# A change to a kernel

A Trainium2 kernel in raw Bass. Each change is traced through the code before it is run; then its result is given, and at the end why.

## The inputs

From the reference program:

~~~python
kernel_name = 'mk_lm_tower_d1_tok_ids1024_r4_05e1aa'
~~~

The reference program's inputs, by name, type and shape:

~~~text
x: int32 [64, 128]
L0_tok_tok_emb: float32 [50257, 256]
L0_tok_pos_emb: float32 [5000, 256]
L0_tok_W_in: float32 [4, 1024, 256]
L0_tok_conv_w: float32 [4, 512, 1, 4]
L0_tok_conv_b: float32 [4, 512]
L0_tok_W_B: float32 [4, 64, 512]
L0_tok_W_C: float32 [4, 512, 64]
L0_tok_D_vec: float32 [4, 512]
L0_tok_W_out: float32 [4, 256, 512]
L0_tok_ln_g: float32 [4, 256]
L0_tok_ln_b: float32 [4, 256]
L0_attn_Wq: float32 [256, 256]
L0_attn_Wk: float32 [256, 256]
L0_attn_Wv: float32 [256, 256]
L0_attn_Wo: float32 [256, 256]
L0_attn_bo: float32 [256]
L0_attn_planes_T: float32 [16, 32]
L0_attn_protos_T: float32 [4, 16]
L0_attn_logit_temp: float32 []
L0_ffn_weight_fp8: float32 [256, 256]
L0_ffn_bias: float32 [256]
L0_ffn_input_scale: float32 [1]
L0_ffn_weight_scale: float32 [1]
~~~

## The kernel

This version passes the check below. Parts that the changes do not touch are left out, as marked.

~~~python
from contextlib import ExitStack
import concourse.bass as bass
from concourse import mybir
ALU = mybir.AluOpType
ACT = mybir.ActivationFunctionType
F32 = mybir.dt.float32
F32R = mybir.dt.float32r
I32 = mybir.dt.int32
U32 = mybir.dt.uint32
AX = mybir.AxisListType
P = 128
DECAY, INP = 0.95, 0.05
# ... lines 13 to 15 left out
def after(step, k):
    return not isinstance(step, int) or step >= k
def tower_block(nc, t, x_res, ident, dims):
    SEQS, T, D, INNER, N, LAYERS = dims
    KC = D // P
    MC = INNER // P
    GT = 4 * T
    G = SEQS * T // GT
    TS = GT // P
    SLOTS = 8
    with ExitStack() as ctx:
        def sb(name, shape, dt=F32):
            return ctx.enter_context(nc.sbuf_tensor(name, shape, dt))
        def ps(name, shape, dt=F32):
            return ctx.enter_context(nc.psum_tensor(name, shape, dt))
        def sem(name):
            return ctx.enter_context(nc.semaphore(name))
        idx = sb("idx", [P, SEQS], I32)
        pos = sb("pos", [P, D])
        decay = sb("decay", [P, GT])
        half_neg = sb("half_neg", [P, TS])
        par_all = sb("par_all", [P, LAYERS, PAR])
        par = sb("par", [P, PAR])
        win_raw = sb("win_raw", [P, KC, 2 * INNER])
# ... lines 40 to 42 left out
        win_h = sb("win_h", [P, KC, 2 * INNER], F32R)
        win_l = sb("win_l", [P, KC, 2 * INNER], F32R)
# ... lines 45 to 49 left out
        xh = [sb(f"xh{i}", [P, KC, GT], F32R) for i in range(2)]
        xl = [sb(f"xl{i}", [P, KC, GT], F32R) for i in range(2)]
# ... lines 52 to 117 left out
        def alive(g):
            return not isinstance(g, int) or 0 <= g < G
        with nc.Block() as block:
            @block.sync
            def _(sp):
# ... lines 123 to 125 left out
                def load_weights(layer):
                    for raw, name in ((win_raw, "win"), (wb_raw, "wb"), (wo_raw, "wo")):
                        sp.dma_start(raw[:], t[name][layer]).then_inc(raw_loaded, 16)
                    for half in range(2):
                        sp.dma_start(wc_raw[half * N:(half + 1) * N, :], t["wc"][layer]).then_inc(raw_loaded, 16)
# ... lines 131 to 135 left out
            def _(pool):
                nc.gpsimd.memset(half_neg[:], -0.5).then_inc(consts_made, 1)
                nc.gpsimd.memset(ident[:], 0.0).then_inc(ident_zeroed, 1)
                pool.wait_ge(ident_zeroed, 1)
                nc.gpsimd.affine_select(out=ident[:], in_=ident[:], compare_op=ALU.not_equal, fill=1.0, base=0,
                                        pattern=[[-1, P]], channel_multiplier=1).then_inc(consts_made, 1)
                pool.wait_ge(consts_loaded, 48)
                for n in range(SEQS):
# ... lines 144 to 148 left out
                def split_x(g, par_, s):
                    pool.wait_ge(x_high, s + 1)
                    nc.gpsimd.tensor_tensor(xl[par_][:], x_res[:, :, bass.ds(g * GT, GT)],
                                            xh[par_][:].bitcast(F32), ALU.subtract).then_inc(x_low, 1)
                def u_lows(g, q, s, ms):
                    for m in ms:
                        pool.wait_ge(u_full, 4 * s + m + 1)
                        if after(g, 1) and m == ms[0]:
                            pool.wait_ge(bu_done, s)
                        nc.gpsimd.tensor_tensor(ul[:, m, :], u[q][m][:], uh[:, m, :].bitcast(F32),
                                                ALU.subtract).then_inc(u_low, 1)
                with pool.Fori(0, LAYERS) as layer:
                    split_x(0, 0, layer * G)
                    def body(i, q):
# ... lines 163 to 165 left out
                        if alive(i - 1):
                            for m in range(MC):
                                pool.wait_ge(y_high, 4 * (s - 1) + m + 1)
                                nc.gpsimd.tensor_tensor(yl[:, m, :], u[1 - q][m][:], yh[:, m, :].bitcast(F32),
                                                        ALU.subtract).then_inc(y_low, 1)
# ... lines 171 to 174 left out
                        if alive(i - 1):
                            for t_ in range(TS // 2):
                                pool.wait_ge(z_var, 2 * (s - 1) + t_ + 1)
                                nc.gpsimd.tensor_tensor(zrstd[:, 2 * t_:2 * t_ + 2], zvar[:, 2 * t_:2 * t_ + 2],
                                                        half_neg[:, 0:2], ALU.pow).then_inc(z_rstd, 1)
                    pipeline(pool, body)
            @block.scalar
            def _(act):
                with act.Fori(0, SEQS // 4) as r:
                    for q in range(2):
                        act.wait_ge(emb_turned, 2 * r + q + 1)
                        nc.scalar.activation(x_res[:, :, bass.ds((2 * r + q) * 2 * T, 2 * T)],
                                             proj[q][:].rearrange("p (k t) -> p k t", k=KC),
                                             ACT.Copy).then_inc(x_ready, 1)
                with act.Fori(0, LAYERS) as layer:
                    act.wait_ge(raw_loaded, 80 * (layer + 1))
                    nc.scalar.activation(win_h[:], win_raw[:], ACT.Copy).then_inc(w_high, 1)
                    nc.scalar.activation(wb_hl[:, :, 0:N], wb_raw[:], ACT.Copy).then_inc(w_high, 1)
                    nc.scalar.activation(wc_h[:], wc_raw[:], ACT.Copy, scale=INP).then_inc(w_high, 1)
                    nc.scalar.activation(wo_h[:], wo_raw[:], ACT.Copy).then_inc(w_high, 1)
                    act.wait_ge(par_ready, layer + 1)
                    def body(i, q):
# ... lines 197 to 205 left out
                        def silu(m):
                            act.wait_ge(conv_tap, 12 * s + 3 * m + 3)
                            if after(i, 1) and m == 0:
# ... lines 209 to 213 left out
                        if alive(i - 1):
                            for m in range(MC):
                                act.wait_ge(y_full, 4 * (s - 1) + m + 1)
                                nc.scalar.activation(yh[:, m, :], u[1 - q][m][:], ACT.Copy).then_inc(y_high, 1)
# ... lines 218 to 234 left out
            def _(dve):
# ... lines 236 to 238 left out
                nc.vector.tensor_copy(ident_r[:], ident[:]).then_inc(consts_made, 1)
                dve.wait_ge(consts_loaded, 48)
                dve.wait_ge(consts_made, 5)
                with dve.Fori(0, SEQS // SLOTS) as r:
                    for j in range(SLOTS):
                        dve.wait_ge(gathered[j], 16 * r + 16)
                        nc.vector.tensor_tensor(emb[:, j, :], emb[:, j, :], pos[:], ALU.add).then_inc(pos_added, 1)
# ... lines 246 to 248 left out
                with dve.Fori(0, LAYERS) as layer:
# ... lines 250 to 253 left out
                    nc.vector.tensor_tensor(win_l[:], win_raw[:], win_h[:].bitcast(F32), ALU.subtract).then_inc(w_split, 1)
                    dve.wait_ge(w_high, 4 * layer + 4)
                    nc.vector.tensor_tensor(wb_hl[:, :, N:2 * N], wb_raw[:], wb_hl[:, :, 0:N].bitcast(F32),
                                            ALU.subtract).then_inc(w_split, 1)
                    nc.vector.scalar_tensor_tensor(wc_l[:], wc_raw[:], INP, wc_h[:].bitcast(F32), ALU.mult,
                                                   ALU.subtract).then_inc(w_split, 1)
                    nc.vector.tensor_tensor(wo_l[:], wo_raw[:], wo_h[:].bitcast(F32), ALU.subtract).then_inc(w_split, 1)
                    dve.wait_ge(par_ready, layer + 1)
                    def body(i, q):
                        s = layer * G + i
                        def conv(m):
# ... lines 265 to 267 left out
                            for n in range(1, 4):
                                if n > 1:
                                    dve.wait_ge(conv_tap, 12 * s + 3 * m + n - 1)
                                nc.vector.scalar_tensor_tensor(
                                    dst[:, :, n:T], src[:, :, 0:T - n], par[:, 4 * m + 3 - n:4 * m + 4 - n],
                                    dst[:, :, n:T], ALU.mult, ALU.add).then_inc(conv_tap, 1)
                        if alive(i):
                            conv(0), conv(1)
                        if alive(i - 1):
                            for m in range(MC):
                                dve.wait_ge(hc_done, 4 * (s - 1) + m + 1)
                                nc.vector.scalar_tensor_tensor(u[1 - q][m][:], u[1 - q][m][:], par[:, 20 + m:21 + m],
                                                               proj[m][:], ALU.mult, ALU.add).then_inc(y_taken, 1)
# ... lines 281 to 289 left out
                        if alive(i - 1):
                            for k in range(TS):
# ... lines 292 to 296 left out
                                if k % 2:
                                    dve.wait_ge(z_mv, 4 * (s - 1) + k + 1)
                                    nc.vector.tensor_scalar(zvar[:, k - 1:k + 1], zmv[:, k - 1:k + 1, 1], EPS, None,
                                                            ALU.add).then_inc(z_var, 1)
                        if alive(i):
                            dve.wait_ge(bu_done, s + 1)
                            nc.vector.tensor_tensor_scan(hs[:], decay[:], bu[:], 0.0, ALU.mult, ALU.add
# ... lines 304 to 307 left out
                            nc.vector.tensor_tensor(hs_l[:], hs[:], hs_h[:].bitcast(F32), ALU.subtract
                                                    ).then_inc(hs_low, 1)
                        if alive(i - 1):
                            if after(i - 1, 1):
                                dve.wait_ge(z_turned, 2 * (s - 1))
                            for k in range(TS):
                                dve.wait_ge(z_rstd, 2 * (s - 1) + k // 2 + 1)
                                nc.vector.tensor_scalar(zn[:, k, :], z[k // 2][:, k % 2, :], zmv[:, k, 0:1],
                                                        zrstd[:, k:k + 1], ALU.subtract, ALU.mult
# ... lines 317 to 319 left out
            def _(pe):
                pe.wait_ge(consts_made, 5)
                def turn_rows(r):
                    for j in range(SLOTS):
                        pair = j // 2
                        pe.wait_ge(pos_added, r * SLOTS + j + 1)
                        if j % 2 == 0 and (after(r, 1) or pair >= 2):
                            pe.wait_ge(x_ready, (SLOTS // 2) * r + pair - 1)
                        for k in range(KC):
                            last = nc.tensor.transpose(
                                proj[pair % 2][:, k * 2 * T + (j % 2) * T:k * 2 * T + (j % 2) * T + T],
                                emb[:, j, k * P:(k + 1) * P], ident[:])
# ... lines 332 to 334 left out
                with pe.Fori(1, SEQS // SLOTS) as r:
                    turn_rows(r)
                with pe.Fori(0, LAYERS) as layer:
                    def body(i, q):
                        s = layer * G + i
                        def in_unit(m, is_gate):
                            bank = proj[2 * (m % 2) + is_gate]
                            if m < 2:
                                if after(i, 1):
# ... lines 344 to 347 left out
                            elif after(i, 1):
                                pe.wait_ge(y_taken, 4 * (s - 1) + 2 * (m - 2) + is_gate + 1)
                            elif is_gate:
# ... lines 351 to 355 left out
                            for w, x in ((win_h, xh), (win_h, xl), (win_l, xh)):
                                for k in range(KC):
# ... lines 358 to 381 left out
                        def turn_back(k):
# ... lines 383 to 385 left out
                            elif after(i - 2, 1):
                                pe.wait_ge(x_ready, 2 * G + 2 * (s - 2))
                            for j in range(TS):
                                last = nc.tensor.transpose(zt[:, j * P:(j + 1) * P], zn[:, j, k * P:(k + 1) * P],
                                                           ident[:])
# ... lines 391 to 393 left out
                        if alive(i - 1):
                            if after(i - 1, 1):
                                pe.wait_ge(z_normed, 4 * (s - 1))
                            for j in range(TS):
                                for k in range(KC):
# ... lines 399 to 416 left out
                        if alive(i):
                            if after(i, 1):
# ... lines 419 to 426 left out
def attention_block(nc, t, x_res, ident, out, dims):
    SEQS, T, D, HEADS, TABLES, BITS = dims
    HD = D // HEADS
    R = 1 << BITS
    S = TABLES * R
    KC = D // P
    HC = 4
    HQ = HEADS // HC
    W = P // HQ
    UNROLL = 4
    with ExitStack() as ctx:
        def sb(name, shape, dt=F32):
            return ctx.enter_context(nc.sbuf_tensor(name, shape, dt))
        def two(name, shape, dt=F32):
            return [sb(f"{name}{i}", shape, dt) for i in range(2)]
        def ps(name, shape, dt=F32):
            return ctx.enter_context(nc.psum_tensor(name, shape, dt))
        def sem(name):
            return ctx.enter_context(nc.semaphore(name))
        e2 = two("e2", [P, HQ, HC, S])
        raw, wkv_raw = (tile[:, 0:2].rearrange("p (k a) c s -> p k (a c s)", k=KC) for tile in e2)
        wq_h, wq_l = sb("wq_h", [P, KC, HEADS * W], F32R), sb("wq_l", [P, KC, HEADS * W], F32R)
        wkv_h, wkv_l = sb("wkv_h", [P, KC, HEADS * W], F32R), sb("wkv_l", [P, KC, HEADS * W], F32R)
        wp_h, wp_l = sb("wp_h", [P, KC, HEADS * W], F32R), sb("wp_l", [P, KC, HEADS * W], F32R)
        protos = sb("protos", [P, HQ * S])
        planes = sb("planes", [P, P // HD * W])
        wo_h, wo_l = sb("awo_h", [P, HC, D], F32R), sb("awo_l", [P, HC, D], F32R)
        wf_h, wf_l = sb("wf_h", [P, KC, D], F32R), sb("wf_l", [P, KC, D], F32R)
# ... lines 455 to 457 left out
        half_neg = sb("ahalf_neg", [P, 1])
        xs = two("xs", [P, KC, T])
        stat, mv, var, rstd = sb("stat", [P, 6]), sb("mv", [P, 2]), sb("var", [P, 1]), sb("rstd", [P, 1])
        nt = two("nt", [P, D])
        nh, nl = sb("nh", [P, KC, 2, T], F32R), sb("nl", [P, KC, 2, T], F32R)
        th = sb("th", [P, 2, HC, T])
        qp = sb("qp", [P, UNROLL, HC, T])
        kv = sb("kv", [P, UNROLL, HEADS * W])
        lmax = sb("lmax", [P, HC, HQ * TABLES])
        e = two("e", [P, HC, HQ * S])
        lsum = sb("lsum", [P, HC, HQ * TABLES])
        lrec = two("lrec", [P, HC, HQ * TABLES])
        bkt = sb("bkt", [P, HC, S])
        bkv = two("bkv", [P, HEADS * W])
        nmx = sb("nmx", [P, HQ, HC])
        ssum = sb("ssum", [P, HQ, HC])
        srec = sb("srec", [P, HQ, HC])
        pe_t = sb("pe_t", [P, HQ, HC, T])
        wo_raw = pe_t[:, 0:2].rearrange("p a c t -> p (a c t)").rearrange("p (c d) -> p c d", d=D)
        oh, ol = sb("oh", [P, HC, T], F32R), sb("ol", [P, HC, T], F32R)
        wk_rows = pe_t[:, 2:3].rearrange("p a c t -> p (a c t)").rearrange("p (k d) -> p k d", d=D)
        wf_raw = pe_t[:, 3:4].rearrange("p a c t -> p (a c t)").rearrange("p (k d) -> p k d", d=D)
        xb = two("xb", [P, KC, T])
        h = sb("h", [P, D])
        hb = sb("hb", [P, D])
        stat2, mv2, var2, rstd2 = sb("stat2", [P, 6]), sb("mv2", [P, 2]), sb("var2", [P, 1]), sb("rstd2", [P, 1])
        v = sb("v", [P, D])
        ulp = sb("ulp", [P, D])
        qv = sb("qv", [P, D])
        qt = sb("qt", [P, KC, T], F32R)
        res = two("res", [P, D])
        big = [ps(f"big{i}", [P, 512]) for i in range(4)]
        rows_bank, even_bank, odd_bank, back_bank = (
            ps(name, [P, 512]) for name in ("rows_bank", "even_bank", "odd_bank", "back_bank"))
        names = """loaded zeroed made scales blocks raw_high w_done wp_in
            xs_copied x_turned stat_in mv_in var_in rstd_in n_in n_turned n_high n_low
            proj_done th_in q_done qp_in kv_done kv_in logits_in lmax_in shifted e_in lsum_in lrec_in p_in
            bucket_in bkt_in bkv_turned bkv_in s_in smax_in es_in srec_in share_in
            es_turned et_in o_in o_high o_low
            xb_copied y_in h_in hb_in stat2_in mv2_in var2_in rstd2_in quant q_turned qt_in f_in res_in""".split()
        sg = {n: sem("a_" + n) for n in names}
        out_sent = [sem(f"out_sent{i}") for i in range(2)]
# ... lines 500 to 511 stand in the diff
            def _(sp):
                sp.dma_start(raw[:], t["wq"]).then_inc(sg["loaded"], 16)
                sp.dma_start(wkv_raw[:], t["wkv"]).then_inc(sg["loaded"], 16)
                sp.dma_start(wk_rows[:], t["wk_rows"]).then_inc(sg["loaded"], 16)
# ... lines 516 to 520 left out
                    sp.dma_start(scal[:, c:c + 1], t[name].partition_broadcast(P)).then_inc(sg["loaded"], 16)
                sp.wait_ge(sg["zeroed"], 2)
                for j in range(P // HD):
                    sp.dma_start(planes[j * HD:(j + 1) * HD, j * W:(j + 1) * W], t["planes"]).then_inc(sg["blocks"], 16)
                for j in range(HQ * TABLES):
# ... lines 526 to 532 stand in the diff
                                     ).then_inc(out_sent[q], 16)
                pipeline(sp, body)
                for q in range(2):
                    sp.wait_ge(out_sent[q], 16 * (SEQS // 2))
            @block.gpsimd
            def _(pool):
                nc.gpsimd.memset(planes[:], 0.0).then_inc(sg["zeroed"], 1)
                nc.gpsimd.memset(protos[:], 0.0).then_inc(sg["zeroed"], 1)
                nc.gpsimd.memset(half_neg[:], -0.5).then_inc(sg["made"], 1)
                pool.wait_ge(sg["made"], 1)
                pool.wait_ge(sg["loaded"], 160)
                def copy_rows(b, q):
                    if after(b, 2):
                        pool.wait_ge(sg["x_turned"], b - 1)
                    nc.gpsimd.tensor_copy(xs[q][:], x_res[:, :, bass.ds(b * T, T)]).then_inc(sg["xs_copied"], 1)
                copy_rows(0, 0)
                def body(i, u):
                    q = u % 2
                    if alive(i - 2):
                        pool.wait_ge(sg["srec_in"], i - 1)
                        for j in range(HQ):
# ... lines 554 to 562 stand in the diff
                        rv = lrec[q][:, c, :].unsqueeze(2).broadcast_to([P, HQ * TABLES, R])
# ... lines 564 to 576 stand in the diff
                        nc.gpsimd.tensor_tensor(hb[:], h[:], bias[:], ALU.add).then_inc(sg["hb_in"], 1)
                    if alive(i):
                        table_share(2), table_share(3)
                    if alive(i - 2):
# ... lines 581 to 588 stand in the diff
                act.wait_ge(sg["loaded"], 160)
                nc.scalar.activation(scal[:, 3:4], scal[:, 0:1], ACT.Exp).then_inc(sg["raw_high"], 1)
                nc.scalar.activation(wq_h[:], raw[:], ACT.Identity, scale=HD ** -0.5).then_inc(sg["raw_high"], 1)
                nc.scalar.activation(wkv_h[:], wkv_raw[:], ACT.Copy).then_inc(sg["raw_high"], 1)
                nc.scalar.activation(wo_h[:], wo_raw[:], ACT.Copy).then_inc(sg["raw_high"], 1)
                act.wait_ge(sg["w_done"], 1)
                nc.scalar.activation(wf_h[:], wf_raw[:], ACT.Copy).then_inc(sg["raw_high"], 1)
                for k in range(KC):
                    act.wait_ge(sg["wp_in"], k + 1)
                    nc.scalar.activation(wp_h[:, k, :], big[k][:], ACT.Copy).then_inc(sg["raw_high"], 1)
                def body(i, u):
                    q, r = u % 2, 1 - u % 2
                    banks = (even_bank, odd_bank)
                    if u % 2 == 0 and alive(i):
                        pairs = [bank[:].rearrange("p (c s t) -> p s c t", c=2, s=2) for bank in banks]
                        for half in range(2):
                            act.wait_ge(sg["proj_done"], i + half + 1)
                            nc.scalar.activation(th[:, :, 2 * half:2 * half + 2, :], pairs[half], ACT.Tanh
                                                 ).then_inc(sg["th_in"], 1)
                        for half in range(2):
                            act.wait_ge(sg["q_done"], i + half + 1)
                            nc.scalar.activation(qp[:, u:u + 2, 2 * half:2 * half + 2, :], pairs[half], ACT.Copy
                                                 ).then_inc(sg["qp_in"], 1)
                        for s in range(2):
                            act.wait_ge(sg["kv_done"], i + s + 1)
                            nc.scalar.activation(kv[:, u + s, :], banks[s][:], ACT.Copy).then_inc(sg["kv_in"], 1)
                    if alive(i - 1):
                        act.wait_ge(sg["bucket_in"], i)
                        nc.scalar.activation(bkt[:], even_bank[:].rearrange("p (c s) -> p c s", c=HC), ACT.Copy
                                             ).then_inc(sg["bkt_in"], 1)
                    def exp_logits(c):
                        act.wait_ge(sg["shifted"], 4 * i + c + 1)
                        nc.scalar.activation(e[q][:, c, :], e[q][:, c, :], ACT.Exp).then_inc(sg["e_in"], 1)
                    def take_turned(j):
                        act.wait_ge(sg["es_turned"], 4 * (i - 2) + j + 1)
                        nc.scalar.activation(pe_t[:, j], banks[1 - j % 2][:].rearrange("p (c t) -> p c t", c=HC),
                                             ACT.Copy).then_inc(sg["et_in"], 1)
                    def exp_scores(j):
                        act.wait_ge(sg["smax_in"], 4 * (i - 1) + j + 1)
                        for c in range(HC):
# ... lines 629 to 666 stand in the diff
                dve.wait_ge(sg["raw_high"], 1)
                nc.vector.tensor_scalar(scal[:, 3:4], scal[:, 3:4], 0.01, 20.0, ALU.max, ALU.min).then_inc(sg["scales"], 1)
                nc.vector.tensor_tensor(scal[:, 5:6], scal[:, 1:2], scal[:, 2:3], ALU.mult).then_inc(sg["scales"], 1)
                nc.vector.reciprocal(scal[:, 6:7], scal[:, 1:2]).then_inc(sg["scales"], 1)
                dve.wait_ge(sg["scales"], 3)
                nc.vector.reciprocal(scal[:, 4:5], scal[:, 3:4]).then_inc(sg["scales"], 1)
                nc.vector.tensor_scalar(wf_raw[:], wf_raw[:], scal[:, 5:6], None, ALU.mult).then_inc(sg["w_done"], 1)
                dve.wait_ge(sg["scales"], 4)
                dve.wait_ge(sg["blocks"], 16 * (P // HD + HQ * TABLES))
                nc.vector.tensor_scalar(protos[:], protos[:], scal[:, 4:5], None, ALU.mult).then_inc(sg["w_done"], 1)
                dve.wait_ge(sg["raw_high"], 7)
                dve.wait_ge(sg["w_done"], 2)
                nc.vector.scalar_tensor_tensor(wq_l[:], raw[:], HD ** -0.5, wq_h[:].bitcast(F32), ALU.mult, ALU.subtract
                                               ).then_inc(sg["w_done"], 1)
                for lo, full, hi in ((wkv_l, wkv_raw, wkv_h), (wo_l, wo_raw, wo_h), (wf_l, wf_raw, wf_h)):
                    nc.vector.tensor_tensor(lo[:], full[:], hi[:].bitcast(F32), ALU.subtract).then_inc(sg["w_done"], 1)
                for k in range(KC):
                    nc.vector.tensor_tensor(wp_l[:, k, :], big[k][:], wp_h[:, k, :].bitcast(F32), ALU.subtract
                                            ).then_inc(sg["w_done"], 1)
                def body(i, u):
                    q = u % 2
                    def shift(c):
                        bank = big[c][:].rearrange("p (a r) -> p a r", r=R)
                        dve.wait_ge(sg["logits_in"], 4 * i + c + 1)
                        nc.vector.tensor_reduce(lmax[:, c, :], bank, AX.X, ALU.max).then_inc(sg["lmax_in"], 1)
                        dve.wait_ge(sg["lmax_in"], 4 * i + c + 1)
                        nc.vector.tensor_tensor(e[q][:, c, :].rearrange("p (a r) -> p a r", r=R), bank,
                                                lmax[:, c, :].unsqueeze(2).broadcast_to([P, HQ * TABLES, R]),
                                                ALU.subtract).then_inc(sg["shifted"], 1)
                    def total(c):
                        dve.wait_ge(sg["e_in"], 4 * i + c + 1)
                        nc.vector.tensor_reduce(lsum[:, c, :], e[q][:, c, :].rearrange("p (a r) -> p a r", r=R),
                                                AX.X, ALU.add).then_inc(sg["lsum_in"], 1)
                        dve.wait_ge(sg["lsum_in"], 4 * i + c + 1)
                        nc.vector.reciprocal(lrec[q][:, c, :], lsum[:, c, :]).then_inc(sg["lrec_in"], 1)
                    def most(j):
# ... lines 703 to 712 stand in the diff
                            dve.wait_ge(sg["hb_in"], b)
                        nc.vector.tensor_tensor(h[:], back_bank[:, D:2 * D], bo[:], ALU.add).then_inc(sg["h_in"], 1)
                        dve.wait_ge(sg["h_in"], b + 1)
                        nc.vector.bn_stats(stat2[:], h[:]).then_inc(sg["stat2_in"], 1)
                        dve.wait_ge(sg["w_done"], 2)
                        dve.wait_ge(sg["stat2_in"], b + 1)
# ... lines 719 to 742 stand in the diff
                        step = [0]
                        def chain(ins):
                            step[0] += 1
                            ins.then_inc(sg["quant"], 1)
                            dve.wait_ge(sg["quant"], 7 * b + step[0])
                        dve.wait_ge(sg["rstd2_in"], b + 1)
                        chain(nc.vector.tensor_scalar(v[:], h[:], mv2[:, 0:1], rstd2[:, 0:1], ALU.subtract, ALU.mult))
                        chain(nc.vector.tensor_scalar(v[:], v[:], scal[:, 6:7], FP8_MAX, ALU.mult, ALU.min))
                        chain(nc.vector.tensor_scalar(v[:], v[:], -FP8_MAX, None, ALU.max))
                        chain(nc.vector.tensor_scalar(ulp[:].bitcast(U32), v[:].bitcast(U32), 0x7F800000, None,
                                                      ALU.bitwise_and))
                        chain(nc.vector.tensor_scalar(ulp[:], ulp[:], 2.0 ** -6, 1.5 * 2.0 ** 20, ALU.max, ALU.mult))
                        chain(nc.vector.tensor_tensor(v[:], v[:], ulp[:], ALU.add))
# ... lines 756 to 777 stand in the diff
                pe.wait_ge(sg["loaded"], 160)
                pe.wait_ge(sg["blocks"], 16 * (P // HD + HQ * TABLES))
                for k in range(KC):
                    for c in range(KC):
                        last = nc.tensor.matmul(big[k][:, c * 256:(c + 1) * 256], wk_rows[:, c, k * P:(k + 1) * P],
# ... lines 783 to 785 left out
                def three(outp, high, low, rhs_high, rhs_low, chunks, final=True):
                    n = 0
                    for l, r in ((high, rhs_high), (high, rhs_low), (low, rhs_high)):
                        for k in range(chunks):
                            last = nc.tensor.matmul(outp, l(k), r(k), start=(n == 0),
                                                    stop=(final and n == 3 * chunks - 1), skip_group_check=True)
                            n += 1
                    return last
                def body(i, u):
                    q, r = u % 2, 1 - u % 2
                    banks = (even_bank, odd_bank)
                    if u % 2 == 0 and alive(i):
                        pe.wait_ge(sg["n_low"], i + 2)
                        for name, high, low in (("proj_done", wp_h, wp_l), ("q_done", wq_h, wq_l)):
                            for half in range(2):
                                if name == "q_done":
                                    pe.wait_ge(sg["th_in"], i + half + 1)
                                elif half and after(i, 3):
                                    pe.wait_ge(sg["o_low"], i - 2)
                                for c in (2 * half, 2 * half + 1):
                                    cut = slice(c * P, (c + 1) * P)
                                    last = three(banks[half][:, c % 2 * 2 * T:(c % 2 + 1) * 2 * T],
                                                 lambda k: high[:, k, cut], lambda k: low[:, k, cut],
                                                 lambda k: nh[:, k].rearrange("p s t -> p (s t)"),
                                                 lambda k: nl[:, k].rearrange("p s t -> p (s t)"), KC)
                                last.then_inc(sg[name], 1)
                        for s in range(2):
                            pe.wait_ge(sg["qp_in"], i + s + 1)
                            three(banks[s][:], lambda k: nh[:, k, s, :], lambda k: nl[:, k, s, :],
                                  lambda k: wkv_h[:, k, :], lambda k: wkv_l[:, k, :], KC).then_inc(sg["kv_done"], 1)
                    if alive(i - 1):
# ... lines 817 to 819 left out
                        for c in range(HC):
                            pe.wait_ge(sg["p_in"], 4 * b + c + 1)
                            for j in range(HQ):
                                hd = c * HQ + j
                                last = nc.tensor.matmul(even_bank[j * W:(j + 1) * W, c * S:(c + 1) * S],
# ... lines 825 to 830 stand in the diff
                        if after(b, 1):
                            pe.wait_ge(sg["res_in"], b)
                        three(back_bank[:, D:2 * D], lambda k: oh[:, k, :], lambda k: ol[:, k, :],
                              lambda k: wo_h[:, k, :], lambda k: wo_l[:, k, :], HC, final=False)
                        pe.wait_ge(sg["xb_copied"], b + 1)
                        for k in range(KC):
# ... lines 837 to 857 stand in the diff
                        for c in range(HC):
                            last = nc.tensor.transpose(even_bank[:, c * P:(c + 1) * P], bkt[:, c, :], ident[:])
                        last.then_inc(sg["bkv_turned"], 1)
                    def turn_scores(j):
                        b = i - 2
                        if j == 0:
                            if u % 2 == 0 and alive(i):
                                pe.wait_ge(sg["kv_in"], i + 2)
                            elif alive(i - 3):
                                pe.wait_ge(sg["o_low"], i - 2)
                        elif j == 1:
                            if alive(i - 1):
                                pe.wait_ge(sg["bkv_in"], i)
# ... lines 871 to 873 left out
                        for c in range(HC):
                            last = nc.tensor.transpose(banks[1 - j % 2][:, c * T:(c + 1) * T], e2[q][:, j, c, :],
                                                       ident[:])
                        last.then_inc(sg["es_turned"], 1)
                    def scores(j):
                        if alive(i):
                            pe.wait_ge(sg["shifted"], 4 * i + j + 1)
                        elif alive(i - 2):
                            pe.wait_ge(sg["es_in"], 4 * (i - 2) + j + 1)
                        for c in range(HC):
                            last = nc.tensor.matmul(big[j][:, c * S:(c + 1) * S],
                                                    qp[j * W:(j + 1) * W, (u - 1) % UNROLL, c, :],
                                                    bkt[j * W:(j + 1) * W, c, :], start=True, stop=True)
                        last.then_inc(sg["s_in"], 1)
                    for j in range(HQ):
                        if alive(i - 2):
# ... lines 890 to 901 stand in the diff
                            pe.wait_ge(sg["et_in"], 4 * b + 4)
                            for c in range(HC):
                                hd = c * HQ + j
                                last = nc.tensor.matmul(odd_bank[j * W:(j + 1) * W, c * T:(c + 1) * T],
# ... lines 906 to 926 stand in the diff
    with ExitStack() as ctx:
        x_res = ctx.enter_context(nc.sbuf_tensor("x_res", [P, D // P, SEQS * T], F32))
        ident = ctx.enter_context(nc.sbuf_tensor("ident", [P, P], F32))
        tower_block(nc, t, x_res, ident, (SEQS, T, D, INNER, N, LAYERS))
        attention_block(nc, t, x_res, ident, out, (SEQS, T, D, HEADS, TABLES, BITS))
def kernel(**inputs):
# ... lines 933 to 940 left out
    bits, protos = a["attn_protos_T"].shape
# ... lines 942 to 956 left out
    arrays = {
# ... lines 958 to 963 left out
        "weight_scale": a["ffn_weight_scale"], "planes": a["attn_planes_T"], "protos": a["attn_protos_T"],
# ... lines 965 to 973 left out
~~~

## The check

Each version is built for the chip and then run in the instruction-level simulator with its race detector on. The run must end, and the outputs must be finite and agree with the reference within bounds. A version can fail by a data race, a semaphore race, a deadlock, NaN or inf, wrong values, a read of memory that it has not written, or a refusal by the build. The simulator fills memory that was never written with NaN and refuses most reads of bytes that still belong to an earlier tile.

## Change 1, to the kernel above

~~~diff
--- before.py
+++ after.py
@@ -500,12 +500,12 @@
         def alive(b):
             return not isinstance(b, int) or 0 <= b < SEQS
         def pipeline(eng, body):
-            for i in range(-2, UNROLL):
+            for i in range(-3, UNROLL):
                 body(i, i % UNROLL)
             with eng.Fori(1, SEQS // UNROLL - 1) as quad:
                 for u in range(UNROLL):
                     body(UNROLL * quad + u, u)
-            for i in range(SEQS - UNROLL, SEQS + 3):
+            for i in range(SEQS - UNROLL, SEQS + 4):
                 body(i, i % UNROLL)
         with nc.Block() as block:
             @block.sync
@@ -526,7 +526,7 @@
                     sp.dma_start(protos[j * BITS:(j + 1) * BITS, j * R:(j + 1) * R], t["protos"]
                                  ).then_inc(sg["blocks"], 16)
                 def body(i, u):
-                    b, q = i - 3, (u + 1) % 2
+                    b, q = i - 4, u % 2
                     if alive(b):
                         sp.wait_ge(sg["res_in"], b + 1)
                         sp.dma_start(out[bass.ds(b, 1), :, :].rearrange("b t d -> t (b d)"), res[q][:]
@@ -554,9 +554,6 @@
                             nc.gpsimd.tensor_tensor(e2[q][:, j], e2[q][:, j],
                                                     srec[:, j, :].unsqueeze(2).broadcast_to([P, HC, S]), ALU.mult
                                                     ).then_inc(sg["share_in"], 1)
-                    if alive(i - 3):
-                        pool.wait_ge(sg["var2_in"], i - 2)
-                        nc.gpsimd.tensor_tensor(rstd2[:], var2[:], half_neg[:], ALU.pow).then_inc(sg["rstd2_in"], 1)
                     def table_share(c):
                         pool.wait_ge(sg["lrec_in"], 4 * i + c + 1)
                         ev = e[q][:, c, :].rearrange("p (a r) -> p a r", r=R)
@@ -564,13 +561,15 @@
                         nc.gpsimd.tensor_tensor(ev, ev, rv, ALU.mult).then_inc(sg["p_in"], 1)
                     if alive(i):
                         table_share(0)
-                    if alive(i + 2):
-                        pool.wait_ge(sg["var_in"], i + 3)
+                    if alive(i + 3):
+                        pool.wait_ge(sg["var_in"], i + 4)
                         nc.gpsimd.tensor_tensor(rstd[:], var[:], half_neg[:], ALU.pow).then_inc(sg["rstd_in"], 1)
                     if alive(i):
                         table_share(1)
                     if alive(i - 3):
                         b = i - 3
+                        pool.wait_ge(sg["var2_in"], b + 1)
+                        nc.gpsimd.tensor_tensor(rstd2[:], var2[:], half_neg[:], ALU.pow).then_inc(sg["rstd2_in"], 1)
                         pool.wait_ge(sg["h_in"], b + 1)
                         if after(b, 1):
                             pool.wait_ge(sg["res_in"], b)
@@ -581,8 +580,8 @@
                         if after(i, 4):
                             pool.wait_ge(sg["y_in"], i - 3)
                         nc.gpsimd.tensor_copy(xb[q][:], x_res[:, :, bass.ds((i - 2) * T, T)]).then_inc(sg["xb_copied"], 1)
-                    if alive(i + 3):
-                        copy_rows(i + 3, 1 - q)
+                    if alive(i + 4):
+                        copy_rows(i + 4, q)
                 pipeline(pool, body)
             @block.scalar
             def _(act):
@@ -629,38 +628,34 @@
                             last = nc.scalar.activation(e2[r][:, j, c, :], big[j][:, c * S:(c + 1) * S], ACT.Exp,
                                                         bias=nmx[:, j, c:c + 1], accum_out=ssum[:, j, c:c + 1])
                         last.then_inc(sg["es_in"], 1)
-                    if alive(i):
-                        exp_logits(0)
-                    if alive(i - 1):
-                        act.wait_ge(sg["bkv_turned"], i)
-                        nc.scalar.activation(bkv[r][:], even_bank[:], ACT.Copy).then_inc(sg["bkv_in"], 1)
-                    if alive(i):
-                        exp_logits(1)
-                    if alive(i - 2):
-                        take_turned(0)
-                    if alive(i):
-                        exp_logits(2)
-                    if alive(i - 2):
-                        take_turned(1)
-                    if alive(i):
-                        exp_logits(3)
-                    for j in range(HQ):
-                        if j < 2 and alive(i - 2):
-                            take_turned(2 + j)
-                        if alive(i - 1):
-                            exp_scores(j)
+                    if alive(i - 4):
+                        act.wait_ge(sg["q_turned"], i - 3)
+                        nc.scalar.activation(qt[:], back_bank[:, 0:D].rearrange("p (k t) -> p k t", k=KC), ACT.Copy
+                                             ).then_inc(sg["qt_in"], 1)
                     if alive(i + 2):
                         act.wait_ge(sg["n_turned"], i + 3)
                         nc.scalar.activation(nh[:, :, q, :], rows_bank[:, D:2 * D].rearrange("p (k t) -> p k t", k=KC),
                                              ACT.Copy).then_inc(sg["n_high"], 1)
+                    if alive(i):
+                        exp_logits(0), exp_logits(1), exp_logits(2)
+                    if alive(i - 1):
+                        act.wait_ge(sg["bkv_turned"], i)
+                        nc.scalar.activation(bkv[r][:], even_bank[:], ACT.Copy).then_inc(sg["bkv_in"], 1)
+                    if alive(i - 2):
+                        take_turned(0)
+                    if alive(i):
+                        exp_logits(3)
+                    if alive(i - 2):
+                        take_turned(1)
+                    for j in range(HQ):
+                        if j < 2 and alive(i - 2):
+                            take_turned(2 + j)
+                        if alive(i - 1):
+                            exp_scores(j)
                     if alive(i - 2):
                         act.wait_ge(sg["o_in"], i - 1)
                         nc.scalar.activation(oh[:], odd_bank[:].rearrange("p (c t) -> p c t", c=HC), ACT.Copy
                                              ).then_inc(sg["o_high"], 1)
-                    if alive(i - 3):
-                        act.wait_ge(sg["q_turned"], i - 2)
-                        nc.scalar.activation(qt[:], back_bank[:, 0:D].rearrange("p (k t) -> p k t", k=KC), ACT.Copy
-                                             ).then_inc(sg["qt_in"], 1)
                 pipeline(act, body)
             @block.vector
             def _(dve):
@@ -703,10 +698,7 @@
                         dve.wait_ge(sg["s_in"], 4 * (i - 1) + j + 1)
                         nc.vector.tensor_reduce(nmx[:, j, :], big[j][:].rearrange("p (c s) -> p c s", c=HC),
                                                 AX.X, ALU.max, negate=True).then_inc(sg["smax_in"], 1)
-                    if alive(i - 2):
-                        dve.wait_ge(sg["es_in"], 4 * (i - 2) + 4)
-                        nc.vector.reciprocal(srec[:], ssum[:]).then_inc(sg["srec_in"], 1)
-                    if alive(i - 3):
+                    def back_stats():
                         b = i - 3
                         dve.wait_ge(sg["y_in"], b + 1)
                         if after(b, 1):
@@ -719,24 +711,43 @@
                         nc.vector.bn_aggr(mv2[:], stat2[:]).then_inc(sg["mv2_in"], 1)
                         dve.wait_ge(sg["mv2_in"], b + 1)
                         nc.vector.tensor_scalar(var2[:], mv2[:, 1:2], EPS, None, ALU.add).then_inc(sg["var2_in"], 1)
+                    if alive(i - 2):
+                        dve.wait_ge(sg["es_in"], 4 * (i - 2) + 4)
+                        nc.vector.reciprocal(srec[:], ssum[:]).then_inc(sg["srec_in"], 1)
+                    if alive(i + 2):
+                        dve.wait_ge(sg["n_high"], i + 3)
+                        nc.vector.tensor_tensor(nl[:, :, q, :], rows_bank[:, D:2 * D].rearrange("p (k t) -> p k t", k=KC),
+                                                nh[:, :, q, :].bitcast(F32), ALU.subtract).then_inc(sg["n_low"], 1)
                     if alive(i):
-                        shift(0), shift(1), shift(2), shift(3)
-                    if alive(i + 2):
-                        dve.wait_ge(sg["x_turned"], i + 3)
+                        shift(0)
+                    if alive(i - 4):
+                        b = i - 4
+                        dve.wait_ge(sg["f_in"], b + 1)
+                        dve.wait_ge(sg["hb_in"], b + 1)
+                        if after(b, 2):
+                            dve.wait_ge(out_sent[q], 8 * (b - q))
+                        nc.vector.tensor_tensor(res[q][:], back_bank[:, D:2 * D], hb[:], ALU.add
+                                                ).then_inc(sg["res_in"], 1)
+                    if alive(i):
+                        shift(1), shift(2), shift(3)
+                    if alive(i + 3):
+                        dve.wait_ge(sg["x_turned"], i + 4)
                         nc.vector.bn_stats(stat[:], rows_bank[:, 0:D]).then_inc(sg["stat_in"], 1)
                         dve.wait_ge(sg["w_done"], 2)
-                        dve.wait_ge(sg["stat_in"], i + 3)
+                        dve.wait_ge(sg["stat_in"], i + 4)
                         nc.vector.bn_aggr(mv[:], stat[:]).then_inc(sg["mv_in"], 1)
-                        dve.wait_ge(sg["mv_in"], i + 3)
+                        dve.wait_ge(sg["mv_in"], i + 4)
                         nc.vector.tensor_scalar(var[:], mv[:, 1:2], EPS, None, ALU.add).then_inc(sg["var_in"], 1)
                     for j in range(HQ):
                         if alive(i):
                             total(j)
                         if alive(i - 1):
                             most(j)
-                    if alive(i + 2):
-                        dve.wait_ge(sg["rstd_in"], i + 3)
-                        nc.vector.tensor_scalar(nt[q][:], rows_bank[:, 0:D], mv[:, 0:1], rstd[:, 0:1], ALU.subtract,
+                        if j == 1 and alive(i - 3):
+                            back_stats()
+                    if alive(i + 3):
+                        dve.wait_ge(sg["rstd_in"], i + 4)
+                        nc.vector.tensor_scalar(nt[1 - q][:], rows_bank[:, 0:D], mv[:, 0:1], rstd[:, 0:1], ALU.subtract,
                                                 ALU.mult).then_inc(sg["n_in"], 1)
                     if alive(i - 3):
                         b = i - 3
@@ -756,22 +767,10 @@
                         if after(b, 1):
                             dve.wait_ge(sg["q_turned"], b)
                         chain(nc.vector.tensor_tensor(qv[:], v[:], ulp[:], ALU.subtract))
-                    if alive(i + 2):
-                        dve.wait_ge(sg["n_high"], i + 3)
-                        nc.vector.tensor_tensor(nl[:, :, q, :], rows_bank[:, D:2 * D].rearrange("p (k t) -> p k t", k=KC),
-                                                nh[:, :, q, :].bitcast(F32), ALU.subtract).then_inc(sg["n_low"], 1)
                     if alive(i - 2):
                         dve.wait_ge(sg["o_high"], i - 1)
                         nc.vector.tensor_tensor(ol[:], odd_bank[:].rearrange("p (c t) -> p c t", c=HC),
                                                 oh[:].bitcast(F32), ALU.subtract).then_inc(sg["o_low"], 1)
-                    if alive(i - 3):
-                        b = i - 3
-                        dve.wait_ge(sg["f_in"], b + 1)
-                        dve.wait_ge(sg["hb_in"], b + 1)
-                        if after(b, 2):
-                            dve.wait_ge(out_sent[1 - q], 8 * (b - (1 - q)))
-                        nc.vector.tensor_tensor(res[1 - q][:], back_bank[:, D:2 * D], hb[:], ALU.add
-                                                ).then_inc(sg["res_in"], 1)
                 pipeline(dve, body)
             @block.tensor
             def _(pe):
@@ -825,6 +824,42 @@
                                                         kv[:, (u - 1) % UNROLL, hd * W:(hd + 1) * W],
                                                         e[r][:, c, j * S:(j + 1) * S], start=True, stop=True)
                         last.then_inc(sg["bucket_in"], 1)
+                    def logits(chunks):
+                        pe.wait_ge(sg["th_in"], i + 2 - q)
+                        for c in chunks:
+                            if alive(i - 2):
+                                pe.wait_ge(sg["es_in"], 4 * (i - 2) + c + 1)
+                            elif i == 1:
+                                pe.wait_ge(sg["shifted"], c + 1)
+                            nc.tensor.matmul(big[c][:], th[:, q, c, :], protos[:], start=True, stop=True
+                                             ).then_inc(sg["logits_in"], 1)
+                    if alive(i - 4):
+                        b = i - 4
+                        pe.wait_ge(sg["quant"], 7 * b + 7)
+                        for k in range(KC):
+                            last = nc.tensor.transpose(back_bank[:, k * P:(k + 1) * P], qv[:, k * P:(k + 1) * P],
+                                                       ident[:])
+                        last.then_inc(sg["q_turned"], 1)
+                    if alive(i + 2):
+                        pe.wait_ge(sg["n_in"], i + 3)
+                        for k in range(KC):
+                            last = nc.tensor.transpose(rows_bank[:, D + k * P:D + (k + 1) * P],
+                                                       nt[q][:, k * P:(k + 1) * P], ident[:])
+                        last.then_inc(sg["n_turned"], 1)
+                    if alive(i):
+                        logits((0, 1))
+                    if alive(i - 4):
+                        b = i - 4
+                        pe.wait_ge(sg["qt_in"], b + 1)
+                        n = 0
+                        for w in (wf_h, wf_l):
+                            for k in range(KC):
+                                last = nc.tensor.matmul(back_bank[:, D:2 * D], qt[:, k, :], w[:, k, :], start=(n == 0),
+                                                        stop=(n == 3))
+                                n += 1
+                        last.then_inc(sg["f_in"], 1)
+                    if alive(i):
+                        logits((2, 3))
                     if alive(i - 3):
                         b = i - 3
                         pe.wait_ge(sg["o_low"], b + 1)
@@ -837,21 +872,12 @@
                             last = nc.tensor.matmul(back_bank[:, D + k * P:D + (k + 1) * P], xb[r][:, k, :], ident[:],
                                                     start=False, stop=(k == KC - 1), skip_group_check=True)
                         last.then_inc(sg["y_in"], 1)
-                    if alive(i):
-                        pe.wait_ge(sg["th_in"], i + 2 - q)
-                        for c in range(HC):
-                            if alive(i - 2):
-                                pe.wait_ge(sg["es_in"], 4 * (i - 2) + c + 1)
-                            elif i == 1:
-                                pe.wait_ge(sg["shifted"], c + 1)
-                            nc.tensor.matmul(big[c][:], th[:, q, c, :], protos[:], start=True, stop=True
-                                             ).then_inc(sg["logits_in"], 1)
-                    if alive(i + 2):
-                        pe.wait_ge(sg["xs_copied"], i + 3)
-                        if after(i + 2, 1):
-                            pe.wait_ge(sg["n_low"], i + 2)
+                    if alive(i + 3):
+                        pe.wait_ge(sg["xs_copied"], i + 4)
+                        if after(i + 3, 1):
+                            pe.wait_ge(sg["n_low"], i + 3)
                         for k in range(KC):
-                            last = nc.tensor.transpose(rows_bank[:, k * P:(k + 1) * P], xs[q][:, k, :], ident[:])
+                            last = nc.tensor.transpose(rows_bank[:, k * P:(k + 1) * P], xs[r][:, k, :], ident[:])
                         last.then_inc(sg["x_turned"], 1)
                     if alive(i - 1):
                         pe.wait_ge(sg["bkt_in"], i)
@@ -890,12 +916,6 @@
                             turn_scores(j)
                         if alive(i - 1):
                             scores(j)
-                    if alive(i + 2):
-                        pe.wait_ge(sg["n_in"], i + 3)
-                        for k in range(KC):
-                            last = nc.tensor.transpose(rows_bank[:, D + k * P:D + (k + 1) * P],
-                                                       nt[q][:, k * P:(k + 1) * P], ident[:])
-                        last.then_inc(sg["n_turned"], 1)
                     if alive(i - 2):
                         b = i - 2
                         for j in range(HQ):
@@ -906,21 +926,6 @@
                                                         bkv[q][:, hd * W:(hd + 1) * W], pe_t[:, j, c, :],
                                                         start=True, stop=True)
                         last.then_inc(sg["o_in"], 1)
-                    if alive(i - 3):
-                        b = i - 3
-                        pe.wait_ge(sg["quant"], 7 * b + 7)
-                        for k in range(KC):
-                            last = nc.tensor.transpose(back_bank[:, k * P:(k + 1) * P], qv[:, k * P:(k + 1) * P],
-                                                       ident[:])
-                        last.then_inc(sg["q_turned"], 1)
-                        pe.wait_ge(sg["qt_in"], b + 1)
-                        n = 0
-                        for w in (wf_h, wf_l):
-                            for k in range(KC):
-                                last = nc.tensor.matmul(back_bank[:, D:2 * D], qt[:, k, :], w[:, k, :], start=(n == 0),
-                                                        stop=(n == 3))
-                                n += 1
-                        last.then_inc(sg["f_in"], 1)
                 pipeline(pe, body)
 def build(nc, t, out, dims):
     SEQS, T, D, INNER, N, LAYERS, HEADS, TABLES, BITS = dims
~~~

### Trace

1. Hunks in order.
- `pipeline`: prologue starts at -3, epilogue ends at SEQS+3.
- SP: output DMA for b=i-4 from `res[u%2]`.
- Pool: `rstd2` pow moves into the `i-3` block before `hb`; `rstd` serves row i+3; `copy_rows(i+4, q)`.
- ACT: `qt` copy (row i-4) and `nh` copy (row i+2) move ahead of the exps; touches `back_bank`, `rows_bank`.
- DVE: the `h` statistics become `back_stats()`, called after `most(1)`; `nl` moves early; `res` add for i-4 sits after `shift(0)`; row statistics and `nt[1-q]` serve i+3.
- PE: `qv` transposes and `f` matmul serve i-4 and come early; `nt[q]` transposes come early; logits split (0,1), (2,3); `xs[r]` transposes serve i+3.

2. Parity. With i=-3, u=1, q=1, r=0. Pool wrote row 0 to `xs[0]`; PE reads `xs[r]`=`xs[0]`. `copy_rows(1, 1)` at i=-3 is read at i=-2 as `xs[r=1]`. `nt[1-q]`=`nt[0]` at i=-3 is read as `nt[q]` at i=-2, q=0. Row b=i-4 has parity q on DVE and SP. `out_sent[q] >= 8*(b-q)`: b=2 gives 16, b=5 gives 32, the DMA of row b-2. All indices agree.

3. Counts. Every stage still runs once per row: row i+3=0 at i=-3, i+4 first gives 1, and row SEQS-1 of the i-4 stage runs at i=SEQS+3. `x_turned`, `stat_in`, `var_in`, `rstd_in` waits of i+4 equal row+1. Static `alive` inside `Fori`: i spans 4..SEQS-5, so i-4>=0 and i+4<=SEQS-1. Within the loop `after(b, 2)` is true for b=0: quad=1, u=0 gives waits `out_sent[0] >= 0`, and u=1 gives b=1, `8*(1-1)=0`. Harmless.

4. Is there a wait cycle in a middle trip i? PE `y` waits `res_in >= i-3`, i.e. row i-4, now made in DVE's trip i after `shift(0)`. That needs `logits(0)` and `f_in`, both earlier on PE, and `hb_in` of row i-4 from Pool's trip i-1. `f` needs `qt_in`: ACT reaches it after `bkt` (needs `bucket_in`, earlier on PE) and `q_turned`. DVE `nl` needs `n_high`, which needs `n_turned`, before `logits(0,1)`. `back_stats` follows `most(0)`, `most(1)`, which need `scores(0)`, `scores(1)`, hence `turn_scores(0)`, `turn_scores(1)`; these need `bkv_in`, and Pool's `share_in` products, first in Pool's trip. ACT's `bkv` follows `exp_logits(2)`, needing `shift(2)`, needing `logits(2)`, early. Pool: `table_share(0)`, `rstd` (DVE `var` precedes `total(0)`), `table_share(1)`, then `var2_in` from `back_stats`; no step before `back_stats` needs later Pool work of trip i. `p_in` is consumed in trip i+1. `xb_copied` for row i-3 came in trip i-1. Lines 871-873 of `turn_scores` are left out; with `et_in`, `take_turned(0)` follows `bkv`, `take_turned(1)` follows `exp_logits(3)`, both reachable. No cycle.

5. `rows_bank` as one bank. PE's `nt` transposes in trip i wait `n_in >= i+3`: DVE's `nt` write for row i+2, the last DVE read of `rows_bank[:, 0:D]` in trip i-1, itself after `bn_stats` and `nl` of that trip by waits (`rstd_in` chain; `x_turned` waits `n_low`). ACT's `nh` waits `n_turned`, DVE's `nl` waits `n_high`, PE's `xs` transposes wait `n_low >= i+3` (row i+2), and `bn_stats` waits `x_turned`. The accesses form one chain.

6. `nh`/`nl` overwrite. Are the projection matmuls finished when `nh[:, :, q]` for row i+2 is written in trip i? For even i they run at the start of PE's trip i, before the `nt` transposes; ACT waits `kv_done` earlier in the trip, and `n_turned`. The Trainium skill, "PSUM — Partial Sum Buffer", states that matmuls start and complete in program order. The projection at even i waits `n_low >= i+2`, row i+1, made in trip i-1. Closed by `n_turned`.

7. `back_bank`. Accesses: PE `qv` transposes to `0:D`, ACT `qt` read, PE `f` to `D:2D`, DVE `res` read, PE `y`, DVE `h` read. The transposes for b=i-4 wait `quant >= 7b+7`, trip i-1, which follows `rstd2_in`, `var2_in`, `h_in` of that row, so the `h` read is complete. `f` waits `qt_in`; `res` waits `f_in`; `y` waits `res_in >= b` with b=i-3. At i=3, b=0, no wait, and no earlier user. At i=4: `f` for row 0, `res` row 0, then `y` row 1 waits `res_in >= 1`. `h` waits `y_in`. Does `f` overwrite `y` before `h` reads it? `y` of row i-4 was read in trip i-1, before `quant`. Serialised.

8. `h`, `hb`, `qt`, `qv`, `v`. `h` for b waits `hb_in >= b`; the `v` chain read of `h` for b-1 finished through `quant` waits. `hb` for b waits `res_in >= b`, the read of `hb` for row b-1, now in the same trip and earlier. `qt` for row b overwrites what `f` of b-1 read: `q_turned` follows it on PE. `qv` waits `q_turned >= b`. `rstd2` rewrite: its reader for b-1 completed before `var2_in` of b by the chain's waits. `mv`, `rstd`, `var` for i+3 all live within one trip; `nt` of the previous row completed before `x_turned` (via `n_in`, `n_turned`, `n_low`).

9. `nt` and `xs` reuse. `nt[1-q]` for row i+3 overwrites row i+1, transposed in trip i-1, before `x_turned` on PE. `copy_rows(i+4)` waits `x_turned >= i+3`, row i+2, the slot's last reader. `xb[q]` keeps its `y_in >= i-3` wait, whose parity is unchanged. At i=-3 `bn_stats` touches only `rows_bank`, apart from `big`.

10. `big` banks. `logits(c)` keeps the `es_in` wait for the scores of row i-2; `most` precedes `exp_scores` via `smax_in`. `three` for `y` used to precede logits; no shared bank.

11. `even_bank`/`odd_bank`. `bkv` copy waits `bkv_turned`; `turn_scores(1)` waits `bkv_in`. For odd i, `turn_scores(0)` waits `o_low >= i-2`. The bucket matmul into `even_bank` has one of its waits in lines 817-819, left out; its previous readers (`take_turned(3)` via `et_in`, `kv_in`) did not move. The projection at half 0 follows `o_in` matmuls that waited `et_in`. Half 1 waits `o_low`. `oh` rewrite for i-2 follows `o_in`, after `y` of i-3 on PE.

12. `srec`, `e`, `lsum`. `srec` at trip i overwrites what Pool read in trip i-1. DVE's `most(1)` in i-1 waited `s_in`, after `turn_scores(1)`, and `most(3)` after `turn_scores(3)`, which consumes the shared `e2`; unchanged at both ends. `shift(c)` writes `e[q]` last read by bucket matmuls of trip i-1, earlier on PE than logits. `ssum` rewrite in trip i follows `smax_in`, which follows `shift`; that relation to the `srec` read is unmoved, and `srec` still opens DVE's trip.

13. Weighing. No cycle, parity or count fault was found, and no new operand or memory appears. The riskiest access is `f` and then `y` writing `back_bank[:, D:2*D]` in one trip around DVE's `res` read; `pe.wait_ge(sg["res_in"], b)` closes it. The forecast is a pass, with residual risk in the waits left out at 817-819 and 871-873.

Verdict before the run: it passes the check (chance of passing: 77 in 100).

### Result

The version failed with a data race.

~~~text
PsumBankConflict: PSUM bank conflict (core 0): PE WRITE(even_bank) and the earlier Activation READ(even_bank) both use PSUM bank 5, partitions 0-31, and nothing orders them: the earlier instruction is Activation instruction #1482 and engine PE is only synchronized with Activation instructions through #1478.
Prior Instruction I-4910 : ACT Activation wait:S[a_bkv_turned]>=1 out=[dt.float32@bkv0_set:[[512, 128], [1, 512]]] in=[dt.float32@even_bank_set:[[512, 128], [1, 512]], 0, 1, 0] func=ActivationFunctionType.Copy  update:S[a_bkv_in]++1
Current Instruction I-6942 :  PE Matmult wait:S[a_n_low]>=4 out=[dt.float32@even_bank_set:[[512, 128], [1, 256]]] in=[dt.float32r@nh_set:[[512, 128], [1, 256]], dt.float32r@wp_h_set:[[1024, 128], [1, 128]]] start_tensor_calc=True stop_tensor_calc=False tile_size=(128, 128) tile_position=(0, 0) 
~~~

## Trying a fix

The message pairs PE's first projection matmul, which waits `n_low` >= 4 and so belongs to trip 2, with the ACT `bkv[0]` copy out of `even_bank`, which waits `bkv_turned` >= 1 and belongs to trip 1. `n_low` reaches 4 after `n_high` reaches 4. The change moved that `nh` copy from behind the `bkv` copy to before `exp_logits(0)`. Counting ACT's trip 1: `nh` is #1478, three exps follow, and `bkv` is #1482, exactly the printed gap. From trip 4 on, the preceding trip's `et_in` wait covers the copy; trip 1 has no row for `turn_scores`. Half 0 therefore needs the `bkv_in` count of the preceding trip. A wait there keeps the early `nh` copy; half 1 writes `odd_bank`, whose trip-0 `kv` reads still precede that `nh`.

~~~diff
--- before.py
+++ after.py
@@ -796,4 +796,6 @@
                     if u % 2 == 0 and alive(i):
                         pe.wait_ge(sg["n_low"], i + 2)
+                        if alive(i - 2):
+                            pe.wait_ge(sg["bkv_in"], i - 1)
                         for name, high, low in (("proj_done", wp_h, wp_l), ("q_done", wq_h, wq_l)):
                             for half in range(2):
~~~

At trip 2 the new wait asks for `bkv_in` >= 1, the increment of the reported copy. In later even trips it asks for `i - 1`, already reached in trip i-1. No cycle arises: that copy needs `bkv_turned` and `exp_logits(2)` of trip i-1, whose PE work is earlier. Trip 0 skips the wait. The remaining risk is another order that the late `nh` or `nl` used to supply, chiefly around the left-out waits, so a pass is likely but not certain. Chance of passing: 85 in 100.

The patched version passed the check.

The run confirms that the reported race is gone and that no deadlock or second fault shows in this check; the patched version was not run on a chip. The patch cures the fault. The one order it adds is that trip 2's projection follows trip 1's `bkv` copy, and the overlap it removes is the race itself; in later even trips the wait is already met. The same wait could stand under `name == "proj_done"` for half 0 alone.

## Why change 1 failed

The rule, from the Trainium skill, "PSUM — Partial Sum Buffer": two engines must not touch one bank × quadrant unordered. Before the change, the order came through two other semaphores: DVE's `n_low` followed ACT's `n_high`, and on ACT the `nh` copy stood behind the `bkv` copy.

A chip would be exposed too (not run): PE needs only `shifted >= 8`, `scores(3)` and `n_low >= 4` before overwriting bytes that ACT may still have to read, and the skill reports wrong reads and status 1004 for such overlap.

The trace in hindsight. Step 11 went wrong: "`turn_scores(1)` waits `bkv_in`" and "The projection at half 0 follows `o_in` matmuls that waited `et_in`." Both hold only where the previous trip has `alive(i - 2)` true. The step assumed the steady state and ran no prologue trip for `even_bank`. The printed `if alive(i - 2):` above the `turn_scores(j)` call and above the `o_in` matmuls shows that trip 1 skips both, while the `bkv` copy runs under `alive(i - 1)`. Listing PE's waits from the `bkv_turned` increment in trip 1 to the projection in trip 2 gives only `shifted` and `n_low >= 4`. The same step's "Half 1 waits `o_low`" holds only from trip 4 on, by `after(i, 3)`. At trip 2 that does no harm, because the moved `nh` copy still follows trip 0's `kv` read of `odd_bank`.

Step 6 checked the moved `nh` copy for its own hazards, not for what its old place ordered. Step 4's "these need `bkv_in`" is, in the printed lines, true of `turn_scores(1)` alone. Step 13's pass rested on step 11. It placed the residual risk in left-out waits, while the missing wait stood among printed lines.

To carry over. When a change moves an instruction earlier in an engine's stream, list the reads and writes that it used to follow, in PSUM and in SBUF, and check who relied on its semaphore for their order, directly or through another engine. Do this for the steady state and also for the prologue and epilogue trips, where a false `alive` drops steady-state waits.
